# A change to a kernel

A Trainium2 kernel in raw Bass. Each change is traced through the code before it is run; then its result is given, and at the end why.

## The inputs

From the reference program:

~~~python
kernel_name = 'mk_xattn_ffn_d1_seqx_r4_8e2e26'
~~~

The reference program's inputs, by name, type and shape:

~~~text
x: float32 [4, 512, 256]
ctx_768: float32 [4, 512, 192]
L0_xattn_Wq: float32 [256, 256]
L0_xattn_bq: float32 [256]
L0_xattn_Wk: float32 [192, 256]
L0_xattn_bk: float32 [256]
L0_xattn_Wv: float32 [192, 256]
L0_xattn_bv: float32 [256]
L0_ffn_Wr: float32 [8, 256]
L0_ffn_W1: float32 [8, 1024, 256]
L0_ffn_b1: float32 [8, 1024]
L0_ffn_W2: float32 [8, 256, 1024]
L0_ffn_b2: float32 [8, 256]
~~~

## The kernel

This version passes the check below. Parts that the changes do not touch are left out, as marked.

~~~python
from contextlib import ExitStack
import concourse.bass as bass
from concourse import mybir
F32 = mybir.dt.float32
ALU = mybir.AluOpType
ACT = mybir.ActivationFunctionType
AX = mybir.AxisListType
P = 128
B, LQ, D = 4, 512, 256
LK, TXT = 512, 192
E, M = 8, 1024
EPS = 1e-5
SCALE = float(D) ** -0.5
QT = LQ // P
KT = LK // P
NT = B * QT
DC = D // P
MC = M // P
TXT2 = TXT - P
F16 = mybir.dt.float16
BF16 = mybir.dt.bfloat16
I32 = mybir.dt.int32
N = NT * P
ROW = D + 4
TR = 2 * P
REGION = TR + N
TILES = (2 * N + E * (TR - 1)) // TR
UNITS = 2 * E
RING = 3
XR = 2
QUARTERS = 4
MQ = MC // QUARTERS
def projection_order():
    order = [("k", 0, 0), ("k", 0, 1)] + [("v", 0, t) for t in range(KT)] + [("xt", 0, 0), ("xt", 0, 1), ("q", 0, 0), ("q", 0, 1)]
    for b in range(B):
        if b:
            order += [("x2t", b - 1, 0), ("x2t", b - 1, 1), ("logits", b - 1, 0)]
        if b + 1 < B:
            order += [("k", b + 1, 0), ("k", b + 1, 1)]
        if b:
            order += [("rank", b - 1, 0)]
        if b + 1 < B:
            order += [("xt", b + 1, 0), ("xt", b + 1, 1)] + [("v", b + 1, t) for t in range(KT)]
            order += [("q", b + 1, 0), ("q", b + 1, 1)]
    order += [("x2t", B - 1, 0), ("x2t", B - 1, 1), ("logits", B - 1, 0), ("rank", B - 1, 0)]
    return {use: n for n, use in enumerate(order)}
def build(nc, x, ctxT, Wq, bq, Wk, bk, Wv, bv, WrT, W1T, b1, W2T, b2, rows, out):
    uses = projection_order()
    with ExitStack() as ctx:
        def psum(name, shape, dt=F32):
            return ctx.enter_context(nc.psum_tensor(name, shape, dt))
        def sem(name):
            return ctx.enter_context(nc.semaphore(name))
        def sb(name, shape, dt=F32, scope=ctx):
            return scope.enter_context(nc.sbuf_tensor(name, shape, dt))
# ... lines 56 to 60 left out
        before = sb("before", [P, P], BF16)
        ones = sb("ones", [P, P], BF16)
        half = sb("half", [P, NT])
        rank8 = sb("rank8", [P, QT, E])
# ... lines 65 to 67 left out
        b1_sb = sb("b1_sb", [P, E, MC])
# ... lines 69 to 72 left out
        sq = sb("sq", [P, UNITS, 2])
# ... lines 74 to 76 left out
        up = sb("up", [P, UNITS, 2], I32)
        down = sb("down", [P, UNITS, 2], I32)
        undo = sb("undo", [P, E])
        base = sb("base", [P, E])
        nextrow = sb("nextrow", [P, B + 1, E])
        expert_of = sb("expert_of", [P, TILES], I32)
        row_of = sb("row_of", [P, TILES], I32)
# ... lines 84 to 90 left out
        wk_sb = sa("wk_sb", [P, 2, D])
        wv_sb = sa("wv_sb", [P, 2, D])
        wr_sb = sa("wr_sb", [P, DC, E])
        bq_sb = sa("bq_sb", [P, DC])
        bqs_sb = sa("bqs_sb", [P, DC])
        bk_sb = sa("bk_sb", [P, DC])
        bv_sb = sa("bv_sb", [P, D])
        b1q = sa("b1q", [P, E, MC])
        x_sb = sa("x_sb", [P, 2, QT, D])
# ... lines 100 to 107 left out
        send = [sa(f"send{k}", [P, QT, ROW]) for k in range(2)]
        stats = sa("stats", [P, 2, NT, 6])
        mv = sa("mv", [P, 2, NT, 2])
        vare = sa("vare", [P, 2, NT])
        rstd = sa("rstd", [P, 2, NT])
        negmax = sa("negmax", [P, NT])
        rowsum = sa("rowsum", [P, NT])
        rowinv = sa("rowinv", [P, NT])
        lg = sa("lg", [P, QT, E])
        ez = sa("ez", [P, QT, E])
        rt = sa("rt", [P, 12, QT, E])
        rc = sa("rc", [P, 12, QT])
        chosen = sa("chosen", [P, QT, E], BF16)
        place = sa("place", [P, B, 2, QT], I32)
# ... lines 122 to 132 left out
        xt = sm("xt", [P, XR, 2, ROW])
# ... lines 134 to 147 left out
        o_ps = [psum(f"o_ps{i}", [P, 512]) for i in range(2)]
        h_ps = [s_ps[0], s_ps[1], t_ps[0], t_ps[1]]
        y_ps = o_ps
        xT_ps = proj[0]
        w_in = sem("w_in")
        wr_in = sem("wr_in")
        b_in = sem("b_in")
        x_in = [sem(f"x_in{i}") for i in range(2)]
        ctx_in = sem("ctx_in")
        b2_in = sem("b2_in")
        zeros_set = sem("zeros_set")
        prep = sem("prep")
        consts = sem("consts")
        bqs_ready = sem("bqs_ready")
        b1q_ready = sem("b1q_ready")
        proj_full = sem("proj_full")
        proj_free = [sem("proj_free_act"), sem("proj_free_dve")]
        ln_var = sem("ln_var")
        ln_rstd = sem("ln_rstd")
        xn_ready = sem("xn_ready")
        ln2_var = sem("ln2_var")
# ... lines 169 to 173 left out
        p_ready = sem("p_ready")
        t_full = sem("t_full")
        pt_ready = [sem("pt_ready_act"), sem("pt_ready_dve")]
        o_full = sem("o_full")
        x2_ready = sem("x2_ready")
        lz_ready = sem("lz_ready")
        ez_ready = sem("ez_ready")
        chosen_ready = sem("chosen_ready")
        gate_ready = sem("gate_ready")
        sent = [sem(f"sent{i}") for i in range(2)]
# ... lines 184 to 204 left out
        g_high = sem("g_high")
        y_biased = sem("y_biased")
        marked = sem("marked")
        def unit_tiles(u):
            e = u // 2
            return (w1h[:, e, :], w1l[:, e, :]) if u % 2 == 0 else (w2h[:, e, :], w2l[:, e, :])
        def wait_rows(eng, t, slot):
# ... lines 212 to 214 left out
        def _(sp):
# ... lines 216 to 222 left out
            def load_ctx(b):
                if b:
                    sp.wait_ge(proj_full, uses["v", b - 1, KT - 1] + 1)
                sp.dma_start(ctx_sb[:, 0, :], ctxT[b, 0:P, :]).then_inc(ctx_in, 16)
                sp.dma_start(ctx_sb[0:TXT2, 1, :], ctxT[b, P:TXT, :]).then_inc(ctx_in, 16)
            sp.dma_start(x_sb[:, 0, :, :], x[0].rearrange("(t p) d -> p t d", p=P)).then_inc(x_in[0], 16)
            for t, a in ((wk_sb, Wk), (wv_sb, Wv)):
                sp.dma_start(t[:, 0, :], a[0:P, :]).then_inc(w_in, 16)
                sp.dma_start(t[0:TXT2, 1, :], a[P:TXT, :]).then_inc(w_in, 16)
            load_ctx(0)
            sp.dma_start(wq_sb[:], Wq.rearrange("(c p) n -> p c n", p=P)).then_inc(w_in, 16)
            sp.dma_start(x_sb[:, 1, :, :], x[1].rearrange("(t p) d -> p t d", p=P)).then_inc(x_in[1], 16)
            sp.dma_start(wr_sb[:], WrT.rearrange("(c p) n -> p c n", p=P)).then_inc(wr_in, 16)
# ... lines 236 to 261 left out
            sp.wait_ge(added, 32 * TILES)
        @block.gpsimd
        def _(pool):
            pool.dma_start(b1_sb[:], b1).then_inc(b_in, 16)
            pool.dma_start(bq_sb[:], bq).then_inc(b_in, 16)
            pool.dma_start(bk_sb[:], bk).then_inc(b_in, 16)
            pool.dma_start(bv_sb[:], bv.partition_broadcast(P)).then_inc(b_in, 16)
            nc.gpsimd.memset(ident[:], 0.0).then_inc(prep, 1)
            nc.gpsimd.memset(ones[:], 1.0).then_inc(prep, 1)
            nc.gpsimd.memset(send[0][:], 0.0).then_inc(prep, 1)
            nc.gpsimd.memset(half[:], -0.5)
            nc.gpsimd.memset(none[:], 0.0)
            nc.gpsimd.memset(sq[:], 0.0)
            pool.wait_ge(prep, 3)
            nc.gpsimd.affine_select(out=ident[:], in_=ident[:], compare_op=ALU.not_equal, fill=1.0, base=0,
                                    pattern=[[-1, P]], channel_multiplier=1)
            nc.gpsimd.affine_select(out=before[:], in_=ones[:], compare_op=ALU.is_gt, fill=0.0, base=0,
# ... lines 279 to 290 left out
                               send[0][:, 0:2, :]).then_inc(zeros_set, 16)
            pool.dma_start(out[N:N + TR, :].rearrange("(h p) d -> p h d", p=P),
                           send[0][:, 0:2, 0:D]).then_inc(spare_set, 16)
            pool.wait_ge(b_in, 64)
            def rsqrt(which, b, var, done):
                pool.wait_ge(var, b + 1)
                nc.gpsimd.tensor_tensor(rstd[:, which, b * QT:(b + 1) * QT], vare[:, which, b * QT:(b + 1) * QT],
                                        half[:, b * QT:(b + 1) * QT], ALU.pow).then_inc(done, 1)
            def add_all(u):
                pool.wait_ge(squared, u + 1)
                nc.gpsimd.partition_all_reduce(total[:, u, :], sq[:, u, :], P, bass.bass_isa.ReduceOp.add).then_inc(summed, 1)
            def normalise(b):
                rsqrt(0, b, ln_var, ln_rstd)
            def add_bv(b):
                pool.wait_ge(xn_ready, b + 1)
                for q in range(QT):
                    nc.gpsimd.tensor_tensor(x_sb[:, b % 2, q, :], x_sb[:, b % 2, q, :], bv_sb[:], ALU.add).then_inc(bv_added, 1)
            def send_rows(b):
                pool.wait_ge(gate_ready, b + 1)
                for k in range(2):
                    for q in range(QT):
                        pool.indirect_dma_start(out=rows, out_offset=bass.IndirectOffsetOnAxis(ap=place[:, b, k, q:q + 1], axis=0),
                                                in_=send[b % 2][:, q, :], in_offset=None).then_inc(sent[b % 2], 16)
            pool.wait_ge(b1q_ready, 1)
            normalise(0)
            add_bv(0)
            for b in range(B):
                add_all(QT * b)
                add_all(QT * b + 1)
                if b + 1 < B:
                    normalise(b + 1)
                add_all(QT * b + 2)
                if b:
                    send_rows(b - 1)
                if b + 1 < B:
                    add_bv(b + 1)
                rsqrt(1, b, ln2_var, ln2_rstd)
                add_all(QT * b + 3)
            send_rows(B - 1)
            pool.wait_ge(stored, 16 * B)
            pool.wait_ge(spare_set, 16)
            def scatter(t, u):
                if not isinstance(t, int) or t:
                    pool.wait_ge(added, t * 32)
                for r in range(2):
                    pool.wait_ge(y_ready, t * 2 + (r + 1))
                    pool.sem_inc(half_done, 1)
                    pool.indirect_dma_start(out=out, out_offset=bass.IndirectOffsetOnAxis(ap=idx[:, u, r:r + 1], axis=0),
                                            in_=y2[:, u, r, :], in_offset=None, compute_op=ALU.add).then_inc(added, 16)
# ... lines 340 to 342 left out
                    scatter(t + k, (k + 1) % 2)
        @block.tensor
        def _(pe):
            pe.wait_ge(consts, 1)
            pe.wait_ge(w_in, 80)
            pe.wait_ge(wr_in, 16)
            def begin(use):
                n = uses[use]
                if n >= 2:
# ... lines 352 to 356 left out
            def keys(b):
                pe.wait_ge(ctx_in, 32 * (b + 1))
                for c in range(DC):
                    bank = begin(("k", b, c))
                    for t in range(2):
                        i = nc.tensor.matmul(bank[:, 0:LK], wk_sb[0:part[t], t, c * P:(c + 1) * P],
                                             ctx_sb[0:part[t], t, :], start=(t == 0), stop=(t == 1))
                    i.then_inc(proj_full, 1)
            def values(b):
                for k in range(KT):
                    bank = begin(("v", b, k))
                    for t in range(2):
                        i = nc.tensor.matmul(bank[:, 0:D], ctx_sb[0:part[t], t, k * P:(k + 1) * P],
                                             wv_sb[0:part[t], t, :], start=(t == 0), stop=(t == 1))
                    i.then_inc(proj_full, 1)
# ... lines 372 to 377 left out
            def turn_x(b):
                pe.wait_ge(xn_ready, b + 1)
                turn_rows("xt", b, xn)
            def queries(b):
                taken(("xt", b, 0))
                taken(("xt", b, 1))
                for c in range(DC):
                    bank = begin(("q", b, c))
                    for t in range(DC):
                        i = nc.tensor.matmul(bank[:, 0:LQ], wq_sb[:, t, c * P:(c + 1) * P], normT[:, t, :],
                                             start=(t == 0), stop=(t == DC - 1))
                    i.then_inc(proj_full, 1)
# ... lines 390 to 408 left out
            def attend(b, q):
                n = QT * b + q
                pe.wait_ge(pt_ready[n % 2], n // 2 + 1)
                if n >= 2:
                    pe.wait_ge(x2_ready, n - 1)
                for k in range(KT):
                    i = nc.tensor.matmul(o_ps[n % 2][:, 0:D], probsT[:, n % 2, k, :], v_sb[:, k, :],
                                         start=(k == 0), stop=(k == KT - 1))
                i.then_inc(o_full, 1)
# ... lines 418 to 440 left out
                                         stop=(k == QT - 1), skip_group_check=True)
                i.then_inc(proj_full, 1)
            keys(0)
            values(0)
            turn_x(0)
            queries(0)
            for b in range(B):
                scores(b, 0)
                scores(b, 1)
                if b:
# ... lines 451 to 461 left out
                    keys(b + 1)
                turn_probs(b, 3)
                attend(b, 2)
                if b:
                    ranks(b - 1)
                if b + 1 < B:
                    turn_x(b + 1)
                attend(b, 3)
                if b + 1 < B:
                    values(b + 1)
                    queries(b + 1)
            turn_normal(B - 1)
# ... lines 474 to 511 left out
            def tile(t, nxt):
                e = pe.value_load(expert_of[0:1, bass.ds(t, 1)], min_val=0, max_val=E - 1)
                hidden(t, e)
                if nxt is not None:
                    turn_tile(t + 1, nxt)
                second(t, e)
# ... lines 518 to 523 left out
            tile(TILES - 1, None)
        @block.scalar
        def _(act):
            act.wait_ge(bqs_ready, 1)
            act.wait_ge(consts, 1)
            def take(use, out_ap, in_ap, bias=None, scale=1.0):
                n = uses[use]
                if n % 2:
                    return
                act.wait_ge(proj_full, n + 1)
                if bias is None:
                    nc.scalar.activation(out_ap, in_ap, ACT.Copy, scale=scale).then_inc(proj_free[0], 1)
                else:
                    nc.scalar.activation(out_ap, in_ap, ACT.Identity, bias=bias, scale=scale).then_inc(proj_free[0], 1)
            def soft(b, q):
                n = QT * b + q
                act.wait_ge(max_ready, n + 1)
                if n >= 2:
                    act.wait_ge(t_full, n - 1)
                nc.scalar.activation(probs[:, n % 2, :], s_ps[n % 2][:, 0:LK], ACT.Exp, bias=negmax[:, n:n + 1],
                                     accum_out=rowsum[:, n:n + 1]).then_inc(p_ready, 1)
            def take_turned(b, q):
                n = QT * b + q
                act.wait_ge(t_full, n + 1)
                if n >= 2:
                    act.wait_ge(o_full, n - 1)
                nc.scalar.activation(probsT[:, 0, :, :].rearrange("p a b -> p (a b)"), t_ps[0][:], ACT.Copy).then_inc(pt_ready[0], 1)
            def square(u):
                act.wait_ge(staged_in[u % RING], 16 * (u // RING + 1))
                nc.scalar.activation(unit_tiles(u)[1].bitcast(BF16), staged[:, u % RING, :], ACT.Square,
                                     accum_out=sq[:, u, 0:1]).then_inc(squared, 1)
# ... lines 555 to 558 left out
            def exps(b):
                act.wait_ge(lz_ready, b + 1)
                nc.scalar.activation(ez[:], rt[:, 0, :, :], ACT.Exp).then_inc(ez_ready, 1)
            def keys(b):
                for c in range(DC):
                    take(("k", b, c), kT[:, c, :], proj[0][:, 0:LK], bias=bk_sb[:, c:c + 1])
            def values(b):
                for k in range(KT):
                    take(("v", b, k), v_sb[:, k, :], proj[0][:, 0:D])
            def queries(b):
                for c in range(DC):
                    take(("q", b, c), qT[:, c, :], proj[0][:, 0:LQ], bias=bqs_sb[:, c:c + 1], scale=SCALE)
            def turned_rows(name, b):
                for c in range(DC):
                    take((name, b, c), normT[:, c, :], proj[0][:])
# ... lines 574 to 579 left out
            def load_x(b):
                act.wait_ge(xn2_ready, b - 1)
                act.wait_ge(stored, 16 * (b - 1))
                act.dma_start(x_sb[:, b % 2, :, :], x[b].rearrange("(t p) d -> p t d", p=P)).then_inc(x_in[b % 2], 16)
            keys(0)
            values(0)
            turned_rows("xt", 0)
            queries(0)
            for b in range(B):
                u = QT * b
                soft(b, 0)
                if b:
# ... lines 592 to 594 left out
                    turned_rows("x2t", b - 1)
                take_turned(b, 0)
                square(u)
                soft(b, 2)
                if b:
                    take(("logits", b - 1, 0), lg[:].rearrange("p a b -> p (a b)"), proj[0][:, 0:QT * E])
                if u:
                    high(u - 1)
                if b:
                    exps(b - 1)
                if b and b + 1 < B:
                    load_x(b + 1)
                soft(b, 3)
                take_turned(b, 2)
                square(u + 1)
# ... lines 610 to 624 left out
            turned_rows("x2t", B - 1)
            take(("logits", B - 1, 0), lg[:].rearrange("p a b -> p (a b)"), proj[0][:, 0:QT * E])
            exps(B - 1)
            act.wait_ge(tables_ready, 1)
            def gelus(t):
                e = act.value_load(expert_of[0:1, bass.ds(t, 1)], min_val=0, max_val=E - 1)
                for s in range(QUARTERS):
                    act.wait_ge(h_full, t * QUARTERS + (s + 1))
                    for m in range(s * MQ, (s + 1) * MQ):
                        i = nc.scalar.activation(g[:, m, :], h_ps[s][:, (m % MQ) * TR:(m % MQ + 1) * TR], ACT.Gelu,
                                                 bias=b1_sb[:, bass.ds(e, 1), m:m + 1].rearrange("p a n -> p (a n)"),
                                                 scale=down[:, bass.ds(e * 2, 1), 0:1].rearrange("p a n -> p (a n)").bitcast(F32))
                    i.then_inc(g_ready, 1)
            with act.Fori(0, TILES) as t:
                gelus(t)
        @block.vector
        def _(dve):
            links = [0]
            def link(ins):
                links[0] += 1
                ins.then_inc(chain, 1)
                dve.wait_ge(chain, links[0])
            dve.wait_ge(b_in, 64)
            dve.wait_ge(consts, 1)
            nc.vector.tensor_scalar(bqs_sb[:], bq_sb[:], SCALE, None, ALU.mult).then_inc(bqs_ready, 1)
            link(nc.vector.tensor_tensor(b1q[:], b1_sb[:], b1_sb[:], ALU.mult))
            link(nc.vector.tensor_scalar(b1q[:], b1q[:], 4.0, None, ALU.mult))
            nc.vector.tensor_reduce(sq[:].rearrange("p (e k) c -> p e k c", k=2)[:, :, 0, 1], b1q[:], AX.X,
                                    ALU.add).then_inc(b1q_ready, 1)
            link(nc.vector.tensor_copy(nextrow[:, 0, :], base[:]))
            def take(use, out_ap, in_ap, *ops):
                n = uses[use]
                if n % 2 == 0:
                    return
                dve.wait_ge(proj_full, n + 1)
                if ops:
                    nc.vector.tensor_scalar(out_ap, in_ap, *ops).then_inc(proj_free[1], 1)
                else:
                    nc.vector.tensor_copy(out_ap, in_ap).then_inc(proj_free[1], 1)
            def moments(which, n, src):
                link(nc.vector.bn_stats(stats[:, which, n, :], src))
                link(nc.vector.bn_aggr(mv[:, which, n, :], stats[:, which, n, :]))
            def variance(which, b, done):
                s = slice(QT * b, QT * (b + 1))
                nc.vector.tensor_scalar(vare[:, which, s], mv[:, which, s, 1], EPS, None, ALU.add).then_inc(done, 1)
            def normal(which, b, q, dst, src):
                n = QT * b + q
                return nc.vector.tensor_scalar(dst, src, mv[:, which, n, 0:1], rstd[:, which, n:n + 1],
                                               ALU.subtract, ALU.mult)
            def ln1_moments(b):
                dve.wait_ge(x_in[b % 2], 16 * (b // 2 + 1))
                for q in range(QT):
                    moments(0, QT * b + q, x_sb[:, b % 2, q, :])
                variance(0, b, ln_var)
            def ln1_apply(b):
                dve.wait_ge(ln_rstd, b + 1)
                if b:
                    dve.wait_ge(proj_full, uses["xt", b - 1, 1] + 1)
                for q in range(QT):
                    i = normal(0, b, q, xn[:, q, :], x_sb[:, b % 2, q, :])
                i.then_inc(xn_ready, 1)
# ... lines 686 to 695 left out
            def row_max(b, q):
                n = QT * b + q
                dve.wait_ge(s_full, n + 1)
                nc.vector.tensor_reduce(negmax[:, n:n + 1], s_ps[n % 2][:, 0:LK], AX.X, ALU.max,
                                        negate=True).then_inc(max_ready, 1)
            def take_turned(b, q):
                n = QT * b + q
                dve.wait_ge(t_full, n + 1)
                if n >= 2:
                    dve.wait_ge(o_full, n - 1)
                nc.vector.tensor_copy(probsT[:, 1, :, :].rearrange("p a b -> p (a b)"), t_ps[1][:]).then_inc(pt_ready[1], 1)
            def residual(b, q):
                n = QT * b + q
                dve.wait_ge(p_ready, n + 1)
                link(nc.vector.reciprocal(rowinv[:, n:n + 1], rowsum[:, n:n + 1]))
                dve.wait_ge(o_full, n + 1)
                dve.wait_ge(bv_added, n + 1)
                nc.vector.scalar_tensor_tensor(out=x_sb[:, b % 2, q, :], in0=o_ps[n % 2][:, 0:D], scalar=rowinv[:, n:n + 1],
                                               in1=x_sb[:, b % 2, q, :], op0=ALU.mult, op1=ALU.add).then_inc(x2_ready, 1)
                dve.wait_ge(x2_ready, n + 1)
                moments(1, n, x_sb[:, b % 2, q, :])
            def scale(u):
                dve.wait_ge(summed, u + 1)
                link(nc.vector.tensor_scalar(bound[:, u, 0:1], total[:, u, 0:1], 2.0, 2.0 ** -100, ALU.mult, ALU.max))
                link(nc.vector.scalar_tensor_tensor(out=bound[:, u, 1:2], in0=bound[:, u, 0:1], scalar=2.0 * D,
                                                    in1=total[:, u, 1:2], op0=ALU.mult, op1=ALU.add))
                link(nc.vector.tensor_scalar(power[:, u, :], bound[:, u, :].bitcast(I32), 24, None, ALU.logical_shift_right))
                link(nc.vector.tensor_scalar(down[:, u, :], power[:, u, :], 2.0 ** 23, 49 * 2.0 ** 23, ALU.mult, ALU.add))
                nc.vector.tensor_scalar(up[:, u, :], power[:, u, :], -2.0 ** 23, 205 * 2.0 ** 23, ALU.mult,
                                        ALU.add).then_inc(scale_ready, 1)
            def low(u):
                dve.wait_ge(high_ready, u + 1)
                hi, lo = unit_tiles(u)
                nc.vector.scalar_tensor_tensor(out=lo, in0=staged[:, u % RING, :], scalar=up[:, u, 0:1].bitcast(F32),
                                               in1=hi, op0=ALU.mult, op1=ALU.subtract).then_inc(low_ready, 1)
            def wide(a):
                return a.unsqueeze(2).to_broadcast([P, QT, E])
# ... lines 733 to 736 left out
                link(nc.vector.tensor_reduce(rc[:, 0, :], lg[:], AX.X, ALU.max))
                nc.vector.tensor_tensor(rt[:, 0, :, :], lg[:], wide(rc[:, 0, :]), ALU.subtract).then_inc(lz_ready, 1)
            def route_first(b):
                dve.wait_ge(ez_ready, b + 1)
                link(nc.vector.tensor_reduce(rc[:, 1, :], ez[:], AX.X, ALU.add))
                link(nc.vector.reciprocal(rc[:, 2, :], rc[:, 1, :]))
                link(nc.vector.tensor_tensor(rt[:, 1, :, :], ez[:], wide(rc[:, 2, :]), ALU.mult))
                link(nc.vector.tensor_reduce(rc[:, 3, :], rt[:, 1, :, :], AX.X, ALU.max))
                link(nc.vector.tensor_tensor(rt[:, 2, :, :], rt[:, 1, :, :], wide(rc[:, 3, :]), ALU.is_equal))
                link(nc.vector.tensor_tensor(rt[:, 2, :, :], rt[:, 2, :, :], rank8[:], ALU.mult))
                link(nc.vector.tensor_reduce(rc[:, 4, :], rt[:, 2, :, :], AX.X, ALU.max))
                link(nc.vector.tensor_tensor(rt[:, 3, :, :], rank8[:], wide(rc[:, 4, :]), ALU.is_equal))
            def route_second(b):
                link(nc.vector.scalar_tensor_tensor(out=rt[:, 4, :, :], in0=rt[:, 3, :, :], scalar=-2.0,
                                                    in1=rt[:, 1, :, :], op0=ALU.mult, op1=ALU.add))
                link(nc.vector.tensor_reduce(rc[:, 5, :], rt[:, 4, :, :], AX.X, ALU.max))
                link(nc.vector.tensor_tensor(rt[:, 5, :, :], rt[:, 4, :, :], wide(rc[:, 5, :]), ALU.is_equal))
                link(nc.vector.tensor_tensor(rt[:, 5, :, :], rt[:, 5, :, :], rank8[:], ALU.mult))
                link(nc.vector.tensor_reduce(rc[:, 6, :], rt[:, 5, :, :], AX.X, ALU.max))
                link(nc.vector.tensor_tensor(rt[:, 6, :, :], rank8[:], wide(rc[:, 6, :]), ALU.is_equal))
                nc.vector.tensor_tensor(chosen[:], rt[:, 3, :, :], rt[:, 6, :, :], ALU.add).then_inc(chosen_ready, 1)
            def route_gates(b):
                to = send[b % 2]
                link(nc.vector.tensor_tensor(rc[:, 7, :], rc[:, 3, :], rc[:, 5, :], ALU.add))
                link(nc.vector.reciprocal(rc[:, 8, :], rc[:, 7, :]))
                nc.vector.tensor_tensor(to[:, :, D], rc[:, 3, :], rc[:, 8, :], ALU.mult)
                nc.vector.tensor_tensor(to[:, :, D + 1], rc[:, 5, :], rc[:, 8, :], ALU.mult)
                nc.vector.tensor_copy(to[:, :, D + 2], rc[:, 4, :])
                nc.vector.tensor_copy(to[:, :, D + 3], token[:, QT * b:QT * (b + 1)])
            def route_places(b):
# ... lines 767 to 769 left out
                link(nc.vector.tensor_tensor(rt[:, 7, :, :], bank[:, 0:QT * E].rearrange("p (q e) -> p q e", e=E), ahead, ALU.add))
                nc.vector.tensor_tensor(nextrow[:, b + 1, :], bank[:, QT * E:QT * E + E], nextrow[:, b, :],
                                        ALU.add).then_inc(proj_free[1], 1)
                for k in range(2):
                    link(nc.vector.tensor_tensor(rt[:, 8 + k, :, :], rt[:, 7, :, :], rt[:, 3 + 3 * k, :, :], ALU.mult))
                    link(nc.vector.tensor_reduce(rc[:, 9 + k, :], rt[:, 8 + k, :, :], AX.X, ALU.add))
                    i = nc.vector.tensor_copy(place[:, b, k, :], rc[:, 9 + k, :])
                i.then_inc(gate_ready, 1)
            def keys(b):
                for c in range(DC):
                    take(("k", b, c), kT[:, c, :], proj[1][:, 0:LK], bk_sb[:, c:c + 1], None, ALU.add)
            def values(b):
                for k in range(KT):
                    take(("v", b, k), v_sb[:, k, :], proj[1][:, 0:D])
            def queries(b):
                for c in range(DC):
                    take(("q", b, c), qT[:, c, :], proj[1][:, 0:LQ], bq_sb[:, c:c + 1], SCALE, ALU.add, ALU.mult)
            def turned_rows(name, b):
                for c in range(DC):
                    take((name, b, c), normT[:, c, :], proj[1][:])
            def take_logits(b):
                take(("logits", b, 0), lg[:].rearrange("p a b -> p (a b)"), proj[1][:, 0:QT * E])
            ln1_moments(0)
            ln1_apply(0)
            keys(0)
            values(0)
            turned_rows("xt", 0)
            queries(0)
            for b in range(B):
# ... lines 799 to 802 left out
                    turned_rows("x2t", b - 1)
                scale(u)
                row_max(b, 2)
                take_turned(b, 1)
                if b:
                    take_logits(b - 1)
                    route_logits(b - 1)
                residual(b, 0)
                row_max(b, 3)
                if u:
                    low(u - 1)
                if b:
                    route_first(b - 1)
                residual(b, 1)
                scale(u + 1)
                if b:
                    route_second(b - 1)
                if b + 1 < B:
                    keys(b + 1)
                    ln1_moments(b + 1)
                take_turned(b, 3)
                if b + 1 < B:
                    ln1_apply(b + 1)
                low(u)
                residual(b, 2)
                if b:
                    route_gates(b - 1)
                    route_places(b - 1)
                if b + 1 < B:
                    turned_rows("xt", b + 1)
                scale(u + 2)
                residual(b, 3)
                variance(1, b, ln2_var)
                if b + 1 < B:
                    values(b + 1)
                low(u + 1)
# ... lines 839 to 881 left out
            nc.vector.tensor_tensor(row_of[:], tv[:, 5, :], tv[:, 6, :], ALU.add)
            nc.vector.tensor_tensor(again[:], tv[:, 4, :], tv[:, 5, :], ALU.subtract).then_inc(tables_ready, 1)
            dve.wait_ge(tables_ready, 1)
            dve.wait_ge(b2_in, 16)
            def take_tile(t):
                dve.wait_ge(turned, t + 1)
                src = xT_ps[:].rearrange("p (c n) -> p c n", c=DC)
                nc.vector.tensor_copy(xh[:], src).then_inc(xs_high, 1)
                dve.wait_ge(xs_high, t + 1)
                nc.vector.tensor_tensor(xl[:], src, xh[:], ALU.subtract).then_inc(xs_ready, 1)
# ... lines 892 to 922 left out
            def tile(t, u, nxt):
                e = dve.value_load(expert_of[0:1, bass.ds(t, 1)], min_val=0, max_val=E - 1)
                for s in range(QUARTERS):
                    split(t, s, e)
                if nxt:
                    take_tile(t + 1)
                mark(t, u, u)
                for r in range(2):
                    result(t, u, r, e)
            take_tile(0)
            tile(0, 0, True)
            tile(1, 1, True)
            with dve.Fori(2, TILES - 2, 2) as t:
                for k in range(2):
                    tile(t + k, k, True)
            tile(TILES - 1, 0, False)
def kernel(x, ctx_768, L0_xattn_Wq, L0_xattn_bq, L0_xattn_Wk, L0_xattn_bk, L0_xattn_Wv, L0_xattn_bv,
# ... lines 940 to 962 left out
    args = [nc.dram_tensor(n, a.shape, mybir.dt.from_np(a.dtype), kind="ExternalInput").ap() for n, a in arrays.items()]
    out = nc.dram_tensor("out", (N + TR, D), F32, kind="ExternalOutput").ap()
    rows = nc.dram_tensor("rows", (E * REGION, ROW), F32).ap()
# ... lines 966 to 969 left out
~~~

## The check

Each version is built for the chip and then run in the instruction-level simulator with its race detector on. The run must end, and the outputs must be finite and agree with the reference within bounds. A version can fail by a data race, a semaphore race, a deadlock, NaN or inf, wrong values, a read of memory that it has not written, or a refusal by the build. The simulator fills memory that was never written with NaN and refuses most reads of bytes that still belong to an earlier tile.

## Change 1, to the kernel above

~~~diff
--- before.py
+++ after.py
@@ -37,10 +37,12 @@
             order += [("x2t", b - 1, 0), ("x2t", b - 1, 1), ("logits", b - 1, 0)]
         if b + 1 < B:
             order += [("k", b + 1, 0), ("k", b + 1, 1)]
+        if b + 1 < B:
+            order += [("xt", b + 1, 0), ("xt", b + 1, 1)]
         if b:
             order += [("rank", b - 1, 0)]
         if b + 1 < B:
-            order += [("xt", b + 1, 0), ("xt", b + 1, 1)] + [("v", b + 1, t) for t in range(KT)]
+            order += [("v", b + 1, t) for t in range(KT)]
             order += [("q", b + 1, 0), ("q", b + 1, 1)]
     order += [("x2t", B - 1, 0), ("x2t", B - 1, 1), ("logits", B - 1, 0), ("rank", B - 1, 0)]
     return {use: n for n, use in enumerate(order)}
@@ -77,6 +79,7 @@
         up = sb("up", [P, UNITS, 2], I32)
         down = sb("down", [P, UNITS, 2], I32)
         undo = sb("undo", [P, E])
+        warm = sb("warm", [P, 2])
         base = sb("base", [P, E])
         nextrow = sb("nextrow", [P, B + 1, E])
         expert_of = sb("expert_of", [P, TILES], I32)
@@ -149,8 +152,10 @@
         h_ps = [s_ps[0], s_ps[1], t_ps[0], t_ps[1]]
         y_ps = o_ps
         xT_ps = proj[0]
+        wk_in = sem("wk_in")
         w_in = sem("w_in")
         wr_in = sem("wr_in")
+        bk_in = sem("bk_in")
         b_in = sem("b_in")
         x_in = [sem(f"x_in{i}") for i in range(2)]
         ctx_in = sem("ctx_in")
@@ -162,6 +167,8 @@
         b1q_ready = sem("b1q_ready")
         proj_full = sem("proj_full")
         proj_free = [sem("proj_free_act"), sem("proj_free_dve")]
+        stats1_ready = sem("stats1_ready")
+        stats2_ready = sem("stats2_ready")
         ln_var = sem("ln_var")
         ln_rstd = sem("ln_rstd")
         xn_ready = sem("xn_ready")
@@ -205,6 +212,7 @@
         g_high = sem("g_high")
         y_biased = sem("y_biased")
         marked = sem("marked")
+        warmed = sem("warmed")
         def unit_tiles(u):
             e = u // 2
             return (w1h[:, e, :], w1l[:, e, :]) if u % 2 == 0 else (w2h[:, e, :], w2l[:, e, :])
@@ -225,11 +233,12 @@
                     sp.wait_ge(proj_full, uses["v", b - 1, KT - 1] + 1)
                 sp.dma_start(ctx_sb[:, 0, :], ctxT[b, 0:P, :]).then_inc(ctx_in, 16)
                 sp.dma_start(ctx_sb[0:TXT2, 1, :], ctxT[b, P:TXT, :]).then_inc(ctx_in, 16)
+            sp.dma_start(wk_sb[:, 0, :], Wk[0:P, :]).then_inc(wk_in, 16)
+            sp.dma_start(wk_sb[0:TXT2, 1, :], Wk[P:TXT, :]).then_inc(wk_in, 16)
+            load_ctx(0)
             sp.dma_start(x_sb[:, 0, :, :], x[0].rearrange("(t p) d -> p t d", p=P)).then_inc(x_in[0], 16)
-            for t, a in ((wk_sb, Wk), (wv_sb, Wv)):
-                sp.dma_start(t[:, 0, :], a[0:P, :]).then_inc(w_in, 16)
-                sp.dma_start(t[0:TXT2, 1, :], a[P:TXT, :]).then_inc(w_in, 16)
-            load_ctx(0)
+            sp.dma_start(wv_sb[:, 0, :], Wv[0:P, :]).then_inc(w_in, 16)
+            sp.dma_start(wv_sb[0:TXT2, 1, :], Wv[P:TXT, :]).then_inc(w_in, 16)
             sp.dma_start(wq_sb[:], Wq.rearrange("(c p) n -> p c n", p=P)).then_inc(w_in, 16)
             sp.dma_start(x_sb[:, 1, :, :], x[1].rearrange("(t p) d -> p t d", p=P)).then_inc(x_in[1], 16)
             sp.dma_start(wr_sb[:], WrT.rearrange("(c p) n -> p c n", p=P)).then_inc(wr_in, 16)
@@ -262,16 +271,13 @@
             sp.wait_ge(added, 32 * TILES)
         @block.gpsimd
         def _(pool):
-            pool.dma_start(b1_sb[:], b1).then_inc(b_in, 16)
-            pool.dma_start(bq_sb[:], bq).then_inc(b_in, 16)
-            pool.dma_start(bk_sb[:], bk).then_inc(b_in, 16)
-            pool.dma_start(bv_sb[:], bv.partition_broadcast(P)).then_inc(b_in, 16)
             nc.gpsimd.memset(ident[:], 0.0).then_inc(prep, 1)
             nc.gpsimd.memset(ones[:], 1.0).then_inc(prep, 1)
             nc.gpsimd.memset(send[0][:], 0.0).then_inc(prep, 1)
             nc.gpsimd.memset(half[:], -0.5)
             nc.gpsimd.memset(none[:], 0.0)
             nc.gpsimd.memset(sq[:], 0.0)
+            nc.gpsimd.memset(warm[:], 0.0)
             pool.wait_ge(prep, 3)
             nc.gpsimd.affine_select(out=ident[:], in_=ident[:], compare_op=ALU.not_equal, fill=1.0, base=0,
                                     pattern=[[-1, P]], channel_multiplier=1)
@@ -291,42 +297,41 @@
                                send[0][:, 0:2, :]).then_inc(zeros_set, 16)
             pool.dma_start(out[N:N + TR, :].rearrange("(h p) d -> p h d", p=P),
                            send[0][:, 0:2, 0:D]).then_inc(spare_set, 16)
-            pool.wait_ge(b_in, 64)
+            pool.wait_ge(b_in, 48)
             def rsqrt(which, b, var, done):
                 pool.wait_ge(var, b + 1)
-                nc.gpsimd.tensor_tensor(rstd[:, which, b * QT:(b + 1) * QT], vare[:, which, b * QT:(b + 1) * QT],
-                                        half[:, b * QT:(b + 1) * QT], ALU.pow).then_inc(done, 1)
+                nc.gpsimd.tensor_scalar(rstd[:, which, b * QT:(b + 1) * QT], mv[:, which, b * QT:(b + 1) * QT, 1],
+                                        EPS, -0.5, ALU.add, ALU.pow).then_inc(done, 1)
             def add_all(u):
                 pool.wait_ge(squared, u + 1)
                 nc.gpsimd.partition_all_reduce(total[:, u, :], sq[:, u, :], P, bass.bass_isa.ReduceOp.add).then_inc(summed, 1)
-            def normalise(b):
-                rsqrt(0, b, ln_var, ln_rstd)
             def add_bv(b):
                 pool.wait_ge(xn_ready, b + 1)
                 for q in range(QT):
                     nc.gpsimd.tensor_tensor(x_sb[:, b % 2, q, :], x_sb[:, b % 2, q, :], bv_sb[:], ALU.add).then_inc(bv_added, 1)
-            def send_rows(b):
+            def send_rows(b, k):
                 pool.wait_ge(gate_ready, b + 1)
-                for k in range(2):
-                    for q in range(QT):
-                        pool.indirect_dma_start(out=rows, out_offset=bass.IndirectOffsetOnAxis(ap=place[:, b, k, q:q + 1], axis=0),
-                                                in_=send[b % 2][:, q, :], in_offset=None).then_inc(sent[b % 2], 16)
+                for q in range(QT):
+                    pool.indirect_dma_start(out=rows, out_offset=bass.IndirectOffsetOnAxis(ap=place[:, b, k, q:q + 1], axis=0),
+                                            in_=send[b % 2][:, q, :], in_offset=None).then_inc(sent[b % 2], 16)
             pool.wait_ge(b1q_ready, 1)
-            normalise(0)
+            rsqrt(0, 0, ln_var, ln_rstd)
             add_bv(0)
             for b in range(B):
                 add_all(QT * b)
                 add_all(QT * b + 1)
                 if b + 1 < B:
-                    normalise(b + 1)
+                    rsqrt(0, b + 1, ln_var, ln_rstd)
+                    add_bv(b + 1)
                 add_all(QT * b + 2)
-                if b:
-                    send_rows(b - 1)
-                if b + 1 < B:
-                    add_bv(b + 1)
                 rsqrt(1, b, ln2_var, ln2_rstd)
+                if b:
+                    send_rows(b - 1, 0)
                 add_all(QT * b + 3)
-            send_rows(B - 1)
+                if b:
+                    send_rows(b - 1, 1)
+            send_rows(B - 1, 0)
+            send_rows(B - 1, 1)
             pool.wait_ge(stored, 16 * B)
             pool.wait_ge(spare_set, 16)
             def scatter(t, u):
@@ -343,9 +348,7 @@
                     scatter(t + k, (k + 1) % 2)
         @block.tensor
         def _(pe):
-            pe.wait_ge(consts, 1)
-            pe.wait_ge(w_in, 80)
-            pe.wait_ge(wr_in, 16)
+            pe.wait_ge(wk_in, 32)
             def begin(use):
                 n = uses[use]
                 if n >= 2:
@@ -441,9 +444,12 @@
                                          stop=(k == QT - 1), skip_group_check=True)
                 i.then_inc(proj_full, 1)
             keys(0)
+            pe.wait_ge(w_in, 48)
             values(0)
+            pe.wait_ge(consts, 1)
             turn_x(0)
             queries(0)
+            pe.wait_ge(wr_in, 16)
             for b in range(B):
                 scores(b, 0)
                 scores(b, 1)
@@ -462,11 +468,11 @@
                     keys(b + 1)
                 turn_probs(b, 3)
                 attend(b, 2)
-                if b:
-                    ranks(b - 1)
                 if b + 1 < B:
                     turn_x(b + 1)
                 attend(b, 3)
+                if b:
+                    ranks(b - 1)
                 if b + 1 < B:
                     values(b + 1)
                     queries(b + 1)
@@ -524,8 +530,11 @@
             tile(TILES - 1, None)
         @block.scalar
         def _(act):
-            act.wait_ge(bqs_ready, 1)
-            act.wait_ge(consts, 1)
+            act.dma_start(bk_sb[:], bk).then_inc(bk_in, 16)
+            act.dma_start(bq_sb[:], bq).then_inc(b_in, 16)
+            act.dma_start(b1_sb[:], b1).then_inc(b_in, 16)
+            act.dma_start(bv_sb[:], bv.partition_broadcast(P)).then_inc(b_in, 16)
+            act.wait_ge(bk_in, 16)
             def take(use, out_ap, in_ap, bias=None, scale=1.0):
                 n = uses[use]
                 if n % 2:
@@ -584,7 +593,9 @@
             keys(0)
             values(0)
             turned_rows("xt", 0)
+            act.wait_ge(bqs_ready, 1)
             queries(0)
+            act.wait_ge(consts, 1)
             for b in range(B):
                 u = QT * b
                 soft(b, 0)
@@ -595,6 +606,8 @@
                     turned_rows("x2t", b - 1)
                 take_turned(b, 0)
                 square(u)
+                if b and b + 1 < B:
+                    load_x(b + 1)
                 soft(b, 2)
                 if b:
                     take(("logits", b - 1, 0), lg[:].rearrange("p a b -> p (a b)"), proj[0][:, 0:QT * E])
@@ -602,8 +615,6 @@
                     high(u - 1)
                 if b:
                     exps(b - 1)
-                if b and b + 1 < B:
-                    load_x(b + 1)
                 soft(b, 3)
                 take_turned(b, 2)
                 square(u + 1)
@@ -625,6 +636,10 @@
             turned_rows("x2t", B - 1)
             take(("logits", B - 1, 0), lg[:].rearrange("p a b -> p (a b)"), proj[0][:, 0:QT * E])
             exps(B - 1)
+            def gelu_table():
+                nc.scalar.activation(warm[:, 1:2], warm[:, 0:1], ACT.Gelu).then_inc(warmed, 1)
+            gelu_table()
+            act.wait_ge(warmed, 1)
             act.wait_ge(tables_ready, 1)
             def gelus(t):
                 e = act.value_load(expert_of[0:1, bass.ds(t, 1)], min_val=0, max_val=E - 1)
@@ -635,8 +650,12 @@
                                                  bias=b1_sb[:, bass.ds(e, 1), m:m + 1].rearrange("p a n -> p (a n)"),
                                                  scale=down[:, bass.ds(e * 2, 1), 0:1].rearrange("p a n -> p (a n)").bitcast(F32))
                     i.then_inc(g_ready, 1)
-            with act.Fori(0, TILES) as t:
+            gelus(0)
+            with act.Fori(1, TILES - 1, 2) as t:
+                gelu_table()
                 gelus(t)
+                act.wait_ge(warmed, (t + 3) // 2)
+                gelus(t + 1)
         @block.vector
         def _(dve):
             links = [0]
@@ -644,14 +663,15 @@
                 links[0] += 1
                 ins.then_inc(chain, 1)
                 dve.wait_ge(chain, links[0])
-            dve.wait_ge(b_in, 64)
-            dve.wait_ge(consts, 1)
-            nc.vector.tensor_scalar(bqs_sb[:], bq_sb[:], SCALE, None, ALU.mult).then_inc(bqs_ready, 1)
-            link(nc.vector.tensor_tensor(b1q[:], b1_sb[:], b1_sb[:], ALU.mult))
-            link(nc.vector.tensor_scalar(b1q[:], b1q[:], 4.0, None, ALU.mult))
-            nc.vector.tensor_reduce(sq[:].rearrange("p (e k) c -> p e k c", k=2)[:, :, 0, 1], b1q[:], AX.X,
-                                    ALU.add).then_inc(b1q_ready, 1)
-            link(nc.vector.tensor_copy(nextrow[:, 0, :], base[:]))
+            def set_out():
+                dve.wait_ge(b_in, 48)
+                dve.wait_ge(consts, 1)
+                nc.vector.tensor_scalar(bqs_sb[:], bq_sb[:], SCALE, None, ALU.mult).then_inc(bqs_ready, 1)
+                link(nc.vector.tensor_tensor(b1q[:], b1_sb[:], b1_sb[:], ALU.mult))
+                link(nc.vector.tensor_scalar(b1q[:], b1q[:], 4.0, None, ALU.mult))
+                nc.vector.tensor_reduce(sq[:].rearrange("p (e k) c -> p e k c", k=2)[:, :, 0, 1], b1q[:], AX.X,
+                                        ALU.add).then_inc(b1q_ready, 1)
+                link(nc.vector.tensor_copy(nextrow[:, 0, :], base[:]))
             def take(use, out_ap, in_ap, *ops):
                 n = uses[use]
                 if n % 2 == 0:
@@ -661,12 +681,11 @@
                     nc.vector.tensor_scalar(out_ap, in_ap, *ops).then_inc(proj_free[1], 1)
                 else:
                     nc.vector.tensor_copy(out_ap, in_ap).then_inc(proj_free[1], 1)
-            def moments(which, n, src):
-                link(nc.vector.bn_stats(stats[:, which, n, :], src))
-                link(nc.vector.bn_aggr(mv[:, which, n, :], stats[:, which, n, :]))
-            def variance(which, b, done):
-                s = slice(QT * b, QT * (b + 1))
-                nc.vector.tensor_scalar(vare[:, which, s], mv[:, which, s, 1], EPS, None, ALU.add).then_inc(done, 1)
+            def aggregate(which, b, ready, done):
+                dve.wait_ge(ready, QT * (b + 1))
+                for q in range(QT):
+                    i = nc.vector.bn_aggr(mv[:, which, QT * b + q, :], stats[:, which, QT * b + q, :])
+                i.then_inc(done, 1)
             def normal(which, b, q, dst, src):
                 n = QT * b + q
                 return nc.vector.tensor_scalar(dst, src, mv[:, which, n, 0:1], rstd[:, which, n:n + 1],
@@ -674,8 +693,8 @@
             def ln1_moments(b):
                 dve.wait_ge(x_in[b % 2], 16 * (b // 2 + 1))
                 for q in range(QT):
-                    moments(0, QT * b + q, x_sb[:, b % 2, q, :])
-                variance(0, b, ln_var)
+                    nc.vector.bn_stats(stats[:, 0, QT * b + q, :], x_sb[:, b % 2, q, :]).then_inc(stats1_ready, 1)
+                aggregate(0, b, stats1_ready, ln_var)
             def ln1_apply(b):
                 dve.wait_ge(ln_rstd, b + 1)
                 if b:
@@ -707,13 +726,12 @@
             def residual(b, q):
                 n = QT * b + q
                 dve.wait_ge(p_ready, n + 1)
-                link(nc.vector.reciprocal(rowinv[:, n:n + 1], rowsum[:, n:n + 1]))
                 dve.wait_ge(o_full, n + 1)
                 dve.wait_ge(bv_added, n + 1)
-                nc.vector.scalar_tensor_tensor(out=x_sb[:, b % 2, q, :], in0=o_ps[n % 2][:, 0:D], scalar=rowinv[:, n:n + 1],
-                                               in1=x_sb[:, b % 2, q, :], op0=ALU.mult, op1=ALU.add).then_inc(x2_ready, 1)
+                nc.vector.scalar_tensor_tensor(out=x_sb[:, b % 2, q, :], in0=o_ps[n % 2][:, 0:D], scalar=rowsum[:, n:n + 1],
+                                               in1=x_sb[:, b % 2, q, :], op0=ALU.divide, op1=ALU.add).then_inc(x2_ready, 1)
                 dve.wait_ge(x2_ready, n + 1)
-                moments(1, n, x_sb[:, b % 2, q, :])
+                nc.vector.bn_stats(stats[:, 1, n, :], x_sb[:, b % 2, q, :]).then_inc(stats2_ready, 1)
             def scale(u):
                 dve.wait_ge(summed, u + 1)
                 link(nc.vector.tensor_scalar(bound[:, u, 0:1], total[:, u, 0:1], 2.0, 2.0 ** -100, ALU.mult, ALU.max))
@@ -737,18 +755,16 @@
                 link(nc.vector.tensor_reduce(rc[:, 0, :], lg[:], AX.X, ALU.max))
                 nc.vector.tensor_tensor(rt[:, 0, :, :], lg[:], wide(rc[:, 0, :]), ALU.subtract).then_inc(lz_ready, 1)
             def route_first(b):
-                dve.wait_ge(ez_ready, b + 1)
-                link(nc.vector.tensor_reduce(rc[:, 1, :], ez[:], AX.X, ALU.add))
-                link(nc.vector.reciprocal(rc[:, 2, :], rc[:, 1, :]))
-                link(nc.vector.tensor_tensor(rt[:, 1, :, :], ez[:], wide(rc[:, 2, :]), ALU.mult))
-                link(nc.vector.tensor_reduce(rc[:, 3, :], rt[:, 1, :, :], AX.X, ALU.max))
-                link(nc.vector.tensor_tensor(rt[:, 2, :, :], rt[:, 1, :, :], wide(rc[:, 3, :]), ALU.is_equal))
-                link(nc.vector.tensor_tensor(rt[:, 2, :, :], rt[:, 2, :, :], rank8[:], ALU.mult))
+                dve.wait_ge(lz_ready, b + 1)
+                link(nc.vector.scalar_tensor_tensor(out=rt[:, 2, :, :], in0=rt[:, 0, :, :], scalar=0.0, in1=rank8[:],
+                                                    op0=ALU.is_equal, op1=ALU.mult))
                 link(nc.vector.tensor_reduce(rc[:, 4, :], rt[:, 2, :, :], AX.X, ALU.max))
                 link(nc.vector.tensor_tensor(rt[:, 3, :, :], rank8[:], wide(rc[:, 4, :]), ALU.is_equal))
             def route_second(b):
+                dve.wait_ge(ez_ready, b + 1)
+                nc.vector.tensor_reduce(rc[:, 3, :], ez[:], AX.X, ALU.max)
                 link(nc.vector.scalar_tensor_tensor(out=rt[:, 4, :, :], in0=rt[:, 3, :, :], scalar=-2.0,
-                                                    in1=rt[:, 1, :, :], op0=ALU.mult, op1=ALU.add))
+                                                    in1=ez[:], op0=ALU.mult, op1=ALU.add))
                 link(nc.vector.tensor_reduce(rc[:, 5, :], rt[:, 4, :, :], AX.X, ALU.max))
                 link(nc.vector.tensor_tensor(rt[:, 5, :, :], rt[:, 4, :, :], wide(rc[:, 5, :]), ALU.is_equal))
                 link(nc.vector.tensor_tensor(rt[:, 5, :, :], rt[:, 5, :, :], rank8[:], ALU.mult))
@@ -770,11 +786,10 @@
                 link(nc.vector.tensor_tensor(rt[:, 7, :, :], bank[:, 0:QT * E].rearrange("p (q e) -> p q e", e=E), ahead, ALU.add))
                 nc.vector.tensor_tensor(nextrow[:, b + 1, :], bank[:, QT * E:QT * E + E], nextrow[:, b, :],
                                         ALU.add).then_inc(proj_free[1], 1)
-                for k in range(2):
-                    link(nc.vector.tensor_tensor(rt[:, 8 + k, :, :], rt[:, 7, :, :], rt[:, 3 + 3 * k, :, :], ALU.mult))
-                    link(nc.vector.tensor_reduce(rc[:, 9 + k, :], rt[:, 8 + k, :, :], AX.X, ALU.add))
-                    i = nc.vector.tensor_copy(place[:, b, k, :], rc[:, 9 + k, :])
-                i.then_inc(gate_ready, 1)
+                nc.vector.tensor_tensor(rt[:, 8, :, :], rt[:, 7, :, :], rt[:, 3, :, :], ALU.mult)
+                link(nc.vector.tensor_tensor(rt[:, 9, :, :], rt[:, 7, :, :], rt[:, 6, :, :], ALU.mult))
+                link(nc.vector.tensor_reduce(rc[:, 9:11, :], rt[:, 8:10, :, :], AX.X, ALU.add))
+                nc.vector.tensor_copy(place[:, b, :, :], rc[:, 9:11, :]).then_inc(gate_ready, 1)
             def keys(b):
                 for c in range(DC):
                     take(("k", b, c), kT[:, c, :], proj[1][:, 0:LK], bk_sb[:, c:c + 1], None, ALU.add)
@@ -790,7 +805,9 @@
             def take_logits(b):
                 take(("logits", b, 0), lg[:].rearrange("p a b -> p (a b)"), proj[1][:, 0:QT * E])
             ln1_moments(0)
+            set_out()
             ln1_apply(0)
+            dve.wait_ge(bk_in, 16)
             keys(0)
             values(0)
             turned_rows("xt", 0)
@@ -809,30 +826,31 @@
                     route_logits(b - 1)
                 residual(b, 0)
                 row_max(b, 3)
+                if b + 1 < B:
+                    ln1_moments(b + 1)
                 if u:
                     low(u - 1)
-                if b:
-                    route_first(b - 1)
+                if b + 1 < B:
+                    ln1_apply(b + 1)
                 residual(b, 1)
                 scale(u + 1)
                 if b:
+                    route_first(b - 1)
+                if b + 1 < B:
+                    keys(b + 1)
+                take_turned(b, 3)
+                if b:
                     route_second(b - 1)
-                if b + 1 < B:
-                    keys(b + 1)
-                    ln1_moments(b + 1)
-                take_turned(b, 3)
-                if b + 1 < B:
-                    ln1_apply(b + 1)
                 low(u)
                 residual(b, 2)
-                if b:
-                    route_gates(b - 1)
-                    route_places(b - 1)
                 if b + 1 < B:
                     turned_rows("xt", b + 1)
                 scale(u + 2)
                 residual(b, 3)
-                variance(1, b, ln2_var)
+                aggregate(1, b, stats2_ready, ln2_var)
+                if b:
+                    route_gates(b - 1)
+                    route_places(b - 1)
                 if b + 1 < B:
                     values(b + 1)
                 low(u + 1)
@@ -882,7 +900,6 @@
             nc.vector.tensor_tensor(row_of[:], tv[:, 5, :], tv[:, 6, :], ALU.add)
             nc.vector.tensor_tensor(again[:], tv[:, 4, :], tv[:, 5, :], ALU.subtract).then_inc(tables_ready, 1)
             dve.wait_ge(tables_ready, 1)
-            dve.wait_ge(b2_in, 16)
             def take_tile(t):
                 dve.wait_ge(turned, t + 1)
                 src = xT_ps[:].rearrange("p (c n) -> p c n", c=DC)
@@ -930,6 +947,7 @@
                 for r in range(2):
                     result(t, u, r, e)
             take_tile(0)
+            dve.wait_ge(b2_in, 16)
             tile(0, 0, True)
             tile(1, 1, True)
             with dve.Fori(2, TILES - 2, 2) as t:
~~~

### Trace

1. The diff in order, without judgement.
- `projection_order`: `xt(b+1)` is placed before `rank(b-1)`.
- New tile `warm` [P,2]; new semaphores `wk_in`, `bk_in`, `stats1_ready`, `stats2_ready`, `warmed`.
- SP: Wk goes to `wk_in`, then ctx, x[0], Wv, Wq.
- Pool: bias loads leave; `warm` memset; `b_in` threshold 48; rsqrt becomes one `tensor_scalar` on `mv`; `add_bv` moves up; `send_rows` is split by k.
- PE: start waits are spread out; `ranks` goes after `attend(b, 3)`.
- ACT: bias DMAs; moved waits; `load_x` earlier; a Gelu preload; the Fori runs by pairs.
- DVE: `set_out`, `aggregate`, divide in `residual`, routing on `ez`, merged places, new order, later `b2_in` wait.

2. Input counts. `wk_in` gets 2×16 and PE waits 32. `w_in` gets Wv twice and Wq once, 48, and PE waits 48 before `values(0)`. `b_in` gets bq, b1, bv, 48; DVE and Pool wait 48. `bk_in` is 16, awaited by both takers. The Trainium skill's page on DMA says only the full count means landed; every wait is for a full total.

3. Who covers moved reads? ACT queries read `bqs_sb` after `bqs_ready`. DVE queries read `bq_sb` after `set_out`. ACT reads `b1_sb` in Gelu; `bqs_ready` follows DVE's `b_in` wait. PE reads `ident` first in `turn_x(0)`, after `consts`. `wr_in` is awaited before the loop, while `logits` first runs for b-1 at b=1. ACT's `square` writes `sq` only after its `consts` wait. `b2_in` precedes the first `tile`, and `take_tile` reads no b2.

4. Does the order change flip the rank bank? Numbers: k0 0-1, v0 2-5, xt0 6-7, q0 8-9, k1 10-11, xt1 12-13, v1 14-17, q1 18-19. At b=1: x2t 20-21, logits 22, k 23-24, xt 25-26, rank 27, v 28-31, q 32-33. At b=2: x2t 34-35, logits 36, k 37-38, xt 39-40, rank 41, v 42-45, q 46-47. Last: x2t 48-49, logits 50, rank 51, then 52-55 with rank 55. Every rank is odd, which suits `proj_free[1]`.

5. Issue order at b=1. PE: keys, turn_x, attend 3, ranks, values, queries. DVE takes 23, 25, then 27 in `route_places`, then 29 and 31. `turned_rows("xt")` stands before `route_places`, and `values` after. ACT takes no rank, so its relative order holds.

6. Can the moved `ln1_apply(b+1)` lock? It needs Pool's rsqrt after `add_all(u+1)`, hence ACT's `square(u+1)`, after `soft(b,3)` and `take_turned(b,2)`. `soft(b,3)` needs `row_max(b,3)`, issued earlier on DVE. `take_turned(b,2)` needs `o_full` 4b+1, from attend(b,0). DVE's own `take_turned(b,1)` and `residual(b,0)` are also earlier. Within the printed lines no later DVE action is needed. `turn_probs` and part of the PE loop are left out.

7. Pool's `add_bv(b+1)` waits for `xn_ready` b+2, which comes from that `ln1_apply`; DVE asks Pool there only for `summed` up to u+1, `ln_rstd` b+2 and bv for batch b. `scale(u+2)` needs `add_all(u+2)`, after `add_bv`. `send_rows(b-1,0)` waits for `gate_ready` b, issued after `aggregate(1,b)`; nothing DVE does before it needs `add_all(u+3)`. The last `scale` of the trip lies in omitted lines beyond `route_places`.

8. PE's `ranks(b-1)` needs `chosen`, from `route_second` before `residual(b,2)`. `residual(b,3)` needs attend(b,3), now before ranks. `chosen` is rewritten a trip later, after `route_places` consumed the rank output. No circle.

9. `load_x(b+1)` runs before `high(u-1)`. It waits for `xn2_ready` b and `stored` 16b. `turned_rows("x2t", b - 1)` is already past, so the normalisation exists. DVE's `ln1_moments(b+1)` is now before `low(u-1)`. Would store(b-1) stand behind a ring load that needs `low(u-1)`? The SP loop, store and load_unit are left out; this stays open and cannot count as a finding. The buffer itself remains protected by the same two waits.

10. Statistics. Four `bn_stats` increments per batch; `aggregate` waits `QT * (b + 1)`: 4, 8, 12, 16. The last aggregate raises `ln_var`; the Trainium skill's PSUM page calls the VectorE queue strict FIFO, so its completion covers the earlier three. Pool computes (var+EPS)^-0.5, the old value, into `rstd`. `stats2_ready` likewise reaches 4(b+1) after `residual(b, 3)`.

11. `residual` divides `o_ps` by `rowsum` after `p_ready`; one PSUM tensor input, one SBUF input, and a [P,1] scalar. The quotient equals the old product within rounding.

12. Routing. `rt[:, 0]` is exactly 0 at the maximum, giving the old first mask. `ez` there is 1; minus 2 gives -1, below any other exp. Gates `rc3/(rc3+rc5)` cancel the softmax denominator. `route_first` drops `ez_ready`, but `route_second` waits for it before reading `ez`, and this also orders ACT's read of `rt[:, 0]` before its next write.

13. Places. `rt[:, 8]` is unlinked, but the following linked product retires after it. The reduction maps [P,2,4,8] to [P,2,4], matching `place[:, b, :, :]`. `rc[:, 3]` has linked instructions behind it before `route_gates`.

14. Gelu loop. TILES = 6136//256 = 23. gelus(0), then t=1,3,...,21 handles 1..22: 23 tiles. `warmed` is 1 first; t=1 raises it to 2 and waits (4)//2=2; t=11 reaches 7 and waits 7; t=21 reaches 12 and waits 12. Each wait orders successive writes to `warm[:, 1:2]`. `warm[:, 0:1]` is set by Pool in the memset group ahead of the constants; the instruction raising `consts` is in an omitted part. Register floor division is the one unusual expression; no printed rule refuses it.

15. Weighing: counts, parity, values and printed orders close. The riskiest new access is `x_sb` reloaded early by `load_x`, closed by `act.wait_ge(stored, 16 * (b - 1))` and the `xn2_ready` wait; the remaining doubt is a deadlock through the omitted SP order. The forecast is a pass.

Verdict before the run: it passes the check (chance of passing: 77 in 100).

### Result

The version was refused by the build.

~~~text
AssertionError: tensor_scalar on nc.gpsimd: op0=add and op1=pow must each be one of bypass, add, subtract, mult, max, min, is_equal, is_gt, is_ge, is_le, is_lt, the Pool engine's TENSOR_SCALAR op set (neuron-cc: NCC_IXCG966 "Instruction engine check failed (Pool)"; a bit-vector op pair is a Vector-engine-only form there, NCC_IBIR766). not_equal and the bit-vector ops run on nc.vector.tensor_scalar; divide, pow, mod and abs_max on neither engine's tensor_scalar
  line 984, in kernel: build(nc, *args, rows, out)
  line 272, in build: @block.gpsimd
  line 318, in _: rsqrt(0, 0, ln_var, ln_rstd)
  line 303, in rsqrt: nc.gpsimd.tensor_scalar(rstd[:, which, b * QT:(b + 1) * QT], mv[:, which, b * QT:(b + 1) * QT, 1],
~~~

## Trying a fix

The build stops in `rsqrt(0, 0, ln_var, ln_rstd)`, Pool's first call. The change replaced the Pool `tensor_tensor` with `ALU.pow` by one `nc.gpsimd.tensor_scalar` with `ALU.add` and `ALU.pow`. The message says that `pow` is outside the op set of Pool's tensor_scalar, and that the Vector engine's tensor_scalar does not take it either, so moving the instruction would not help. No event order matters, because nothing ran. A repair has to add EPS before the power and take the power in the tensor_tensor form that the passing kernel used, with `half` as exponent. Adding EPS at the end of `aggregate` on DVE needs one wait after the last `bn_aggr` and no new semaphore. On Pool it would need an extra completion wait. Both uses of `rsqrt` share these lines.

~~~diff
--- before.py
+++ after.py
@@ -301,6 +301,6 @@
             def rsqrt(which, b, var, done):
                 pool.wait_ge(var, b + 1)
-                nc.gpsimd.tensor_scalar(rstd[:, which, b * QT:(b + 1) * QT], mv[:, which, b * QT:(b + 1) * QT, 1],
-                                        EPS, -0.5, ALU.add, ALU.pow).then_inc(done, 1)
+                nc.gpsimd.tensor_tensor(rstd[:, which, b * QT:(b + 1) * QT], vare[:, which, b * QT:(b + 1) * QT],
+                                        half[:, b * QT:(b + 1) * QT], ALU.pow).then_inc(done, 1)
             def add_all(u):
                 pool.wait_ge(squared, u + 1)
@@ -686,5 +686,7 @@
                 for q in range(QT):
                     i = nc.vector.bn_aggr(mv[:, which, QT * b + q, :], stats[:, which, QT * b + q, :])
-                i.then_inc(done, 1)
+                link(i)
+                s = slice(QT * b, QT * (b + 1))
+                nc.vector.tensor_scalar(vare[:, which, s], mv[:, which, s, 1], EPS, None, ALU.add).then_inc(done, 1)
             def normal(which, b, q, dst, src):
                 n = QT * b + q
~~~

The refused op pair is gone, and both replacement instructions stood in the passing kernel. `link` orders the last `bn_aggr`, and in-order completion covers the three before it. `ln_var` and `ln2_var` still rise once per batch; `vare` and `half` are still allocated. The build stopped before the DVE block, so `ALU.divide` in `residual`'s `scalar_tensor_tensor` is untested; the message rules divide out only for tensor_scalar. That and the left-out SP order are the main risks. Chance of passing: 60 in 100.

The patched version was refused by the build.

~~~text
DOES NOT COMPILE: (TensorScalarPtr: I-2989)Source Kernel "kernel:"File "kernel.py",line 733 [INTERNAL_ERROR] [NCC_IXCG864] ISA check failed
 6# 0x0000558B38A5A59B in bin/walrus_driver
[cut]
~~~

### A second try, on top of the first

The first fault is gone: the assembler now builds every block, and a second fault that it hid appears. The back end's ISA check rejects a TensorScalarPtr at kernel.py line 733; the message is cut and names no operation. By the diff's numbering `def residual` stood at line 726 and its `scalar_tensor_tensor` at 731. The first try added two lines above it, in `aggregate`, so line 733 is that instruction. The change had turned its `op0` from `ALU.mult` with `rowinv` into `ALU.divide` by `rowsum`, after dropping the reciprocal. The earlier message excludes divide from tensor_scalar on both engines, and this refusal fits it. The repair has to divide without that op: form `rowinv` after `p_ready`, wait for it, then multiply. No other printed line uses divide.

~~~diff
--- before.py
+++ after.py
@@ -729,8 +729,9 @@
                 n = QT * b + q
                 dve.wait_ge(p_ready, n + 1)
+                link(nc.vector.reciprocal(rowinv[:, n:n + 1], rowsum[:, n:n + 1]))
                 dve.wait_ge(o_full, n + 1)
                 dve.wait_ge(bv_added, n + 1)
-                nc.vector.scalar_tensor_tensor(out=x_sb[:, b % 2, q, :], in0=o_ps[n % 2][:, 0:D], scalar=rowsum[:, n:n + 1],
-                                               in1=x_sb[:, b % 2, q, :], op0=ALU.divide, op1=ALU.add).then_inc(x2_ready, 1)
+                nc.vector.scalar_tensor_tensor(out=x_sb[:, b % 2, q, :], in0=o_ps[n % 2][:, 0:D], scalar=rowinv[:, n:n + 1],
+                                               in1=x_sb[:, b % 2, q, :], op0=ALU.mult, op1=ALU.add).then_inc(x2_ready, 1)
                 dve.wait_ge(x2_ready, n + 1)
                 nc.vector.bn_stats(stats[:, 1, n, :], x_sb[:, b % 2, q, :]).then_inc(stats2_ready, 1)
~~~

The reciprocal and the multiply are the lines of the passing kernel. `rowinv` is still allocated, and `link` makes the multiply wait for it. The other new `scalar_tensor_tensor`, in `route_first`, uses `is_equal` and `mult`, which is a small build risk. Nothing has run in the simulator yet, so a race in the reordered statistics and routing, or a deadlock through the left-out SP and ACT lines, could still show. The printed orders close, which favours a pass. Chance of passing: 77 in 100.

The patched version passed the check.

The run confirms the two repairs together: the build accepts the version and the simulator's check passes; it was not run on a chip. The patch cures both faults for the check. It gives up the fused add and power on Pool and the direct division by `rowsum`, and brings back two `link` waits on DVE, one per `aggregate` and one per `residual`. The new load order, split `send_rows`, reordered routing and Gelu preload stay.

## Why change 1 failed

Two rules decide the case, both from the build. The first comes from the assembler: each op of a `tensor_scalar` on Pool must be in the Pool engine's op set for that instruction, whatever another Pool instruction accepts. The version before the change kept to it by taking the power in a `tensor_tensor` against `half`, with EPS already added to `vare` on DVE.

The second comes from the back end's ISA check, which refused the `scalar_tensor_tensor` in `residual` once the assembler was satisfied. The cut message names no op. With `ALU.mult` by `rowinv` in place of `ALU.divide` by `rowsum` the same instruction passed, so the runs bear out that divide is not allowed there. Before the change a linked `reciprocal` kept division out of the instruction.

The values that the change aimed at were sound, and both refusals came before any semaphore, bank or value was tried.

On a chip. The build refuses this version, so no program exists and nothing reaches a chip.

The trace in hindsight. Step 10 went wrong. It says "Pool computes (var+EPS)^-0.5, the old value, into `rstd`" and closes on arithmetic and counts. The legality of `ALU.pow` in the new instruction was never asked, although step 1 had listed the change of instruction.

The printed code gave a cue: the old version kept a whole tile, `half`, filled with -0.5 by a memset, and a separate DVE pass for EPS, where one `tensor_scalar` with two immediates would have been shorter. After change 1 neither `half` nor `vare` has a printed reader; only the memset of `half` remains. That hints at a restriction and does not prove it; the op set itself is the checker's rule.

Step 11 has the same gap, and there it hid the second fault: it checked the memories and the scalar's shape in `residual`, but not whether `ALU.divide` is allowed in `scalar_tensor_tensor`. The old `reciprocal` followed by a multiply was the matching cue. The first message spoke only of `tensor_scalar`, and the build had stopped in the Pool block; the second run brought the refusal out. Step 15 ranked a deadlock as the remaining doubt, but the patched version passed with the reordered code in place.

To carry over. When a change folds separate instructions into one, such as a Pool `tensor_tensor` and an add into one `tensor_scalar`, or a `reciprocal` and a multiply into a `scalar_tensor_tensor` with divide, check each ALU op against the op set of the new instruction on that engine; `pow` accepted in `tensor_tensor` does not carry over to `tensor_scalar`.
